# Attention scores and the softmax row maximum: the first query tile's split products are regrouped across the score bank, and the vector engine adds the parts

A Trainium2 kernel in raw Bass, reviewed for correctness before it was run.

## The reference

~~~python
import numpy as np
import jax
import jax.numpy as jnp
def _softmax(x, axis=-1):
    return jax.nn.softmax(x, axis=axis)
def _gelu(x):
    return jax.nn.gelu(x, approximate=True)
def _silu(x):
    return jax.nn.silu(x)
def _sigmoid(x):
    return jax.nn.sigmoid(x)
def _layernorm(x, axis=-1, eps=1e-05):
    m = jnp.mean(x, axis=axis, keepdims=True)
    v = jnp.var(x, axis=axis, keepdims=True)
    return (x - m) / jnp.sqrt(v + eps)
def _scatter_add(tgt, idx, src, axis=0):
    return tgt.at[idx].add(src)
def _segment_sum(src, seg, n):
    return jax.ops.segment_sum(src, seg, n)
kernel_name = 'mk_sandwich_d1_jaxref_r8_31ab17'
def setup_inputs(seed: int=0):
    np.random.seed(seed)
    _w = jnp.asarray
    def _L0_attn_setup():
        import jax, jax.numpy as jnp
        import numpy as np
        B, S, HID = (2, 256, 256)
        H, HKV, D = (16, 4, 128)
        ROPE_BASE = 1000000.0
        EPS = 1e-05
        def _layernorm(x, g, b):
            mu = jnp.mean(x, axis=-1, keepdims=True)
            var = jnp.mean(jnp.square(x - mu), axis=-1, keepdims=True)
            return (x - mu) * jax.lax.rsqrt(var + EPS) * g + b
        def _rope_tables(seq_len, dim, base):
            inv_freq = 1.0 / base ** (jnp.arange(0, dim, 2, dtype=jnp.float32) / dim)
            t = jnp.arange(seq_len, dtype=jnp.float32)
            freqs = jnp.outer(t, inv_freq)
            cos = jnp.concatenate([jnp.cos(freqs), jnp.cos(freqs)], axis=-1)
            sin = jnp.concatenate([jnp.sin(freqs), jnp.sin(freqs)], axis=-1)
            return (cos, sin)
        def _rotate_half(x):
            x1, x2 = jnp.split(x, 2, axis=-1)
            return jnp.concatenate([-x2, x1], axis=-1)
        key = jax.random.key(seed)
        k1, k2, k3 = jax.random.split(key, 3)
        return {'x': jax.random.normal(k1, (B, S, HID), dtype=jnp.float32), 'w_qkv': jax.random.normal(k2, ((H + 2 * HKV) * D, HID), dtype=jnp.float32) * 0.02, 'w_o': jax.random.normal(k3, (HID, H * D), dtype=jnp.float32) * 0.02, 'qn_g': jnp.ones((D,), jnp.float32), 'qn_b': jnp.zeros((D,), jnp.float32), 'kn_g': jnp.ones((D,), jnp.float32), 'kn_b': jnp.zeros((D,), jnp.float32)}
    _L0_attn_in = _L0_attn_setup()
    def _L0_ffn_setup():
        import jax, jax.numpy as jnp
        import numpy as np
        B, L, D = (2, 128, 256)
        E, K = (8, 2)
        H, HS = (176, 352)
        key = jax.random.key(seed)
        ks = jax.random.split(key, 9)
        s = 0.02
        return {'x': jax.random.normal(ks[0], (B, L, D), dtype=jnp.float32), 'gate_w': jax.random.normal(ks[1], (E, D), dtype=jnp.float32) * s, 'w_gate': jax.random.normal(ks[2], (E, D, H), dtype=jnp.float32) * s, 'w_up': jax.random.normal(ks[3], (E, D, H), dtype=jnp.float32) * s, 'w_down': jax.random.normal(ks[4], (E, H, D), dtype=jnp.float32) * s, 'shgate_w': jax.random.normal(ks[5], (D,), dtype=jnp.float32) * s, 'shw_gate': jax.random.normal(ks[6], (D, HS), dtype=jnp.float32) * s, 'shw_up': jax.random.normal(ks[7], (D, HS), dtype=jnp.float32) * s, 'shw_down': jax.random.normal(ks[8], (HS, D), dtype=jnp.float32) * s}
    _L0_ffn_in = _L0_ffn_setup()
    _d = {'L0_attn_x': _L0_attn_in['x'], 'L0_attn_w_qkv': _L0_attn_in['w_qkv'], 'L0_attn_w_o': _L0_attn_in['w_o'], 'L0_attn_qn_g': _L0_attn_in['qn_g'], 'L0_attn_qn_b': _L0_attn_in['qn_b'], 'L0_attn_kn_g': _L0_attn_in['kn_g'], 'L0_attn_kn_b': _L0_attn_in['kn_b'], 'L0_ffn_gate_w': _L0_ffn_in['gate_w'], 'L0_ffn_w_gate': _L0_ffn_in['w_gate'], 'L0_ffn_w_up': _L0_ffn_in['w_up'], 'L0_ffn_w_down': _L0_ffn_in['w_down'], 'L0_ffn_shgate_w': _L0_ffn_in['shgate_w'], 'L0_ffn_shw_gate': _L0_ffn_in['shw_gate'], 'L0_ffn_shw_up': _L0_ffn_in['shw_up'], 'L0_ffn_shw_down': _L0_ffn_in['shw_down']}
    _x0 = _d['L0_attn_x']
    _d['L0_attn_x'] = jax.random.normal(jax.random.fold_in(jax.random.key(seed), 1), (8, 256, 256), dtype=_x0.dtype)
    del _x0
    return _d
def reference(L0_attn_x, L0_attn_w_qkv, L0_attn_w_o, L0_attn_qn_g, L0_attn_qn_b, L0_attn_kn_g, L0_attn_kn_b, L0_ffn_gate_w, L0_ffn_w_gate, L0_ffn_w_up, L0_ffn_w_down, L0_ffn_shgate_w, L0_ffn_shw_gate, L0_ffn_shw_up, L0_ffn_shw_down):
    def _L0_attn_ref(x, w_qkv, w_o, qn_g, qn_b, kn_g, kn_b):
        import jax, jax.numpy as jnp
        import numpy as np
        B, S, HID = (2, 256, 256)
        H, HKV, D = (16, 4, 128)
        ROPE_BASE = 1000000.0
        EPS = 1e-05
        def _layernorm(x, g, b):
            mu = jnp.mean(x, axis=-1, keepdims=True)
            var = jnp.mean(jnp.square(x - mu), axis=-1, keepdims=True)
            return (x - mu) * jax.lax.rsqrt(var + EPS) * g + b
        def _rope_tables(seq_len, dim, base):
            inv_freq = 1.0 / base ** (jnp.arange(0, dim, 2, dtype=jnp.float32) / dim)
            t = jnp.arange(seq_len, dtype=jnp.float32)
            freqs = jnp.outer(t, inv_freq)
            cos = jnp.concatenate([jnp.cos(freqs), jnp.cos(freqs)], axis=-1)
            sin = jnp.concatenate([jnp.sin(freqs), jnp.sin(freqs)], axis=-1)
            return (cos, sin)
        def _rotate_half(x):
            x1, x2 = jnp.split(x, 2, axis=-1)
            return jnp.concatenate([-x2, x1], axis=-1)
        b, s, _ = x.shape
        qkv = jnp.einsum('bsh,oh->bso', x, w_qkv)
        q, k, v = jnp.split(qkv, [H * D, (H + HKV) * D], axis=-1)
        q = q.reshape(b, s, H, D).transpose(0, 2, 1, 3)
        k = k.reshape(b, s, HKV, D).transpose(0, 2, 1, 3)
        v = v.reshape(b, s, HKV, D).transpose(0, 2, 1, 3)
        q = _layernorm(q, qn_g, qn_b)
        k = _layernorm(k, kn_g, kn_b)
        cos, sin = _rope_tables(s, D, ROPE_BASE)
        q = q * cos + _rotate_half(q) * sin
        k = k * cos + _rotate_half(k) * sin
        rep = H // HKV
        k = jnp.repeat(k, rep, axis=1)
        v = jnp.repeat(v, rep, axis=1)
        scores = jnp.einsum('bhqd,bhkd->bhqk', q, k) / jnp.sqrt(jnp.float32(D))
        causal = jnp.triu(jnp.ones((s, s), dtype=bool), k=1)
        scores = jnp.where(causal, -jnp.inf, scores)
        weights = jax.nn.softmax(scores, axis=-1)
        attn = jnp.einsum('bhqk,bhkd->bhqd', weights, v)
        attn = attn.transpose(0, 2, 1, 3).reshape(b, s, H * D)
        return jnp.einsum('bsd,od->bso', attn, w_o)
    def _L0_ffn_ref(x, gate_w, w_gate, w_up, w_down, shgate_w, shw_gate, shw_up, shw_down):
        import jax, jax.numpy as jnp
        import numpy as np
        B, L, D = (2, 128, 256)
        E, K = (8, 2)
        H, HS = (176, 352)
        b, l, d = x.shape
        xf = x.reshape(-1, d)
        logits = jnp.einsum('td,ed->te', xf.astype(jnp.float32), gate_w)
        probs = jax.nn.softmax(logits.astype(jnp.float32), axis=-1)
        weights, indices = jax.lax.top_k(probs, K)
        weights = (weights / weights.sum(-1, keepdims=True)).astype(x.dtype)
        onehot = jax.nn.one_hot(indices, E, dtype=x.dtype)
        combine = jnp.einsum('tk,tke->te', weights, onehot)
        g = jnp.einsum('td,edh->teh', xf, w_gate)
        u = jnp.einsum('td,edh->teh', xf, w_up)
        h = jax.nn.silu(g) * u
        out = jnp.einsum('teh,ehd,te->td', h.astype(jnp.float32), w_down.astype(jnp.float32), combine.astype(jnp.float32))
        sgate = jax.nn.sigmoid(xf @ shgate_w)[:, None]
        sh = jax.nn.silu(xf @ shw_gate) * (xf @ shw_up) @ shw_down
        out = out + (sgate * sh).astype(jnp.float32)
        return out.astype(x.dtype).reshape(b, l, d)
    x = L0_attn_x
    x = x + _layernorm(_L0_attn_ref(_layernorm(x, axis=-1), L0_attn_w_qkv, L0_attn_w_o, L0_attn_qn_g, L0_attn_qn_b, L0_attn_kn_g, L0_attn_kn_b), axis=-1)
    x = x + _layernorm(_L0_ffn_ref(_layernorm(x, axis=-1), L0_ffn_gate_w, L0_ffn_w_gate, L0_ffn_w_up, L0_ffn_w_down, L0_ffn_shgate_w, L0_ffn_shw_gate, L0_ffn_shw_up, L0_ffn_shw_down), axis=-1)
    return x
_drawn_inputs = setup_inputs
def setup_inputs(seed=0):
    import zlib
    import numpy as np
    out = dict(_drawn_inputs(seed))
    spreads = {'L0_attn_qn_g': (1.0, 0.2),
     'L0_attn_qn_b': (0.0, 0.1),
     'L0_attn_kn_g': (1.0, 0.2),
     'L0_attn_kn_b': (0.0, 0.1)}
    factors = {}
    for name, (base, spread) in spreads.items():
        noise = np.random.default_rng([zlib.crc32(name.encode()), seed]).standard_normal(out[name].shape)
        drawn = base * np.exp(spread * noise) if base else spread * noise
        out[name] = jnp.asarray(drawn.astype(out[name].dtype))
    for name, factor in factors.items():
        out[name] = (out[name] * factor).astype(out[name].dtype)
    return out
~~~

## The kernel before

This version passed the check below.

Parts that the change does not touch are left out, as marked.

~~~python
from contextlib import ExitStack
import concourse.bass as bass
from concourse import mybir
ALU = mybir.AluOpType
ACT = mybir.ActivationFunctionType
AXX = mybir.AxisListType.X
F32 = mybir.dt.float32
F32R = mybir.dt.float32r
BF16 = mybir.dt.bfloat16
NB = 8
S = 256
HID = 256
H = 16
HKV = 4
D = 128
NE = 8
HE = 176
NHID = NE * HE + 2 * HE
CH = 384
NCH = -(-NHID // CH)
LAST = NHID - (NCH - 1) * CH
NR = 10
NT = NB * S // 128
NG = NB * HKV
NU = 2 * NG
NHEAD = NB * H
EPS = 1e-5
QKW = 640
GW = 768
class Queue:
    def __init__(self, sem):
        self.sem, self.n, self.ops, self.seen = sem, 0, [], {}
    def wait(self, *tokens):
        for tok in tokens:
# ... lines 35 to 37 left out
            if self.seen.get(id(sem), 0) < value:
                self.seen[id(sem)] = value
                self.ops.append((sem, value, None))
    def do(self, fn, signal=True):
        self.ops.append((None, 0, (fn, signal)))
        if signal:
            self.n += 1
        return (self.sem, self.n)
    def dma(self, fn, sem, value=16):
        self.ops.append((sem, -1, (fn, True)))
        return (sem, value)
    def emit(self, eng):
        for sem, value, op in self.ops:
# ... lines 51 to 58 left out
def program(nc, x_d, wqkv_d, wo_d, gb_d, gu_d, wd_d, cs_d, const_d, out_d):
    with ExitStack() as ctx:
        def sb(name, shape, dt=F32):
            return ctx.enter_context(nc.sbuf_tensor(name, shape, dt))
        def pb(name, cols):
            return ctx.enter_context(nc.psum_tensor(name, [128, cols], F32))
        def sem(name):
            return ctx.enter_context(nc.semaphore(name))
        X = sb("X", [128, NT, HID])
        WQ = sb("WQ", [128, HKV, 2, 2, GW], F32R)
        WO = sb("WO", [128, 2, H, HID], F32R)
        stage = sb("stage", [128, 6144])
        tables = sb("tables", [128, 3, 2, 5, D])
        TA, TB, TC = (tables[:, i, :, :, :] for i in range(3))
        const = sb("const", [128, 448])
        ident = const[:, 0:128]
        mask = const[:, 128:384]
        tri = const[:, 384:448]
        hT = sb("hT", [128, 2, 2, 2, S], F32R)
        hrow = sb("hrow", [128, 2, HID])
        t1 = sb("t1", [128, 3, QKW])
        t2 = sb("t2", [128, 2, QKW])
        qT = sb("qT", [128, 2, 2, 5, S], F32R)
        vh = sb("vh", [128, 4, 2, 2, D], F32R)
        P = sb("P", [128, 4, 384])
        PT = sb("PT", [128, 2, 2, 384], F32R)
# ... lines 85 to 96 left out
        lr = sb("lr", [128, 4])
        nmx = sb("nmx", [128, 4, 2])
        sums = sb("sums", [128, 4, 2])
        rinv = sb("rinv", [128, 4, 2])
# ... lines 101 to 107 left out
        pT = pb("pT", 512)
        pS = [pb("pS0", 512), pb("pS1", 512)]
        pP = pb("pP", 512)
        pA = pb("pA", 512)
        pO = pb("pO", 512)
        pe, act, dve, pool, sp = (Queue(sem(n)) for n in ("s_pe", "s_act", "s_dve", "s_pool", "s_sp"))
        s_out = sem("s_out")
        loads = []
        def load(dst, src, *after):
            s = sem(f"s_ld{len(loads)}")
            loads.append(s)
            sp.wait(*after)
            return sp.dma(lambda e: e.dma_start(dst, src), s)
        def f(ap):
            return ap.bitcast(F32)
        def mm3(out, left, right, start, stop):
            (lh, ll), (rh, rl) = left, right
            for i, (a, b) in enumerate(((lh, rh), (lh, rl), (ll, rh))):
                tok = pe.do(lambda e, a=a, b=b, i=i: e.matmul(
                    out, a, b, start=start and i == 0, stop=stop and i == 2, skip_group_check=True),
                    signal=stop and i == 2)
            return tok
        def rsqrt(src, dst, scale, *after):
            n = dst.shape[1]
            pool.wait(*after)
            a = pool.do(lambda e: e.tensor_scalar(dst, src, scale, EPS, ALU.mult, ALU.add))
            pool.wait(a, t_half)
            return pool.do(lambda e: e.tensor_tensor(dst, dst, half[:, 0:n], ALU.pow))
        d_x = {0: load(X[:, 0:2, :], x_d[:, 0:2, :])}
        d_const = load(const[:, :], const_d)
# ... lines 138 to 143 left out
        for b in range(1, NB):
            d_x[b] = load(X[:, 2 * b:2 * b + 2, :], x_d[:, 2 * b:2 * b + 2, :])
        t_half = pool.do(lambda e: e.memset(half[:, :], -0.5))
        k_st = {}
        k_h = {}
        k_hT = {}
        k_hT_pe = {}
        last_qkv = {}
        free_T = [None]
        free_A = [None]
        def ln1_stats(b):
            dve.wait(d_x[b], k_h.get(b - 1))
            for t in range(2):
                a = dve.do(lambda e, t=t: e.bn_stats(st[:, t, :], X[:, 2 * b + t, :]))
            dve.wait(a)
            for t in range(2):
                a = dve.do(lambda e, t=t: e.bn_aggr(mv[:, t, :], st[:, t, :]))
            k_st[b] = rsqrt(mv[:, 0:2, 1], lr[:, 0:2], 1.0, a)
        def ln1_apply(b):
            dve.wait(k_st[b], k_hT_pe.get(b - 1))
            for t in range(2):
                k_h[b] = dve.do(lambda e, t=t: e.tensor_scalar(
                    hrow[:, t, :], X[:, 2 * b + t, :], mv[:, t, 0:1], lr[:, t:t + 1], ALU.subtract, ALU.mult))
        def ln1_pe(b):
            pe.wait(k_h[b], d_const, free_A[0])
            for kk in range(2):
                for t in range(2):
                    p = pe.do(lambda e, kk=kk, t=t: e.transpose(
                        pA[:, kk * 256 + t * 128:kk * 256 + t * 128 + 128],
                        hrow[:, t, kk * 128:kk * 128 + 128], ident), signal=(kk == 1 and t == 1))
            k_hT_pe[b] = p
        def ln1_evac(b):
            src = pA[:, :].rearrange("p (k c) -> p k c", k=2)
            act.wait(k_hT_pe[b], last_qkv.get(b - 2))
            hi = act.do(lambda e: e.activation(hT[:, b % 2, 0, :, :], src, ACT.Copy))
            dve.wait(hi)
            k_hT[b] = free_A[0] = dve.do(lambda e: e.tensor_tensor(
                hT[:, b % 2, 1, :, :], src, f(hT[:, b % 2, 0, :, :]), ALU.subtract))
        k_wq = {}
        k_wm = {}
        k_wc = {}
        k_whi = {}
        def prep_wq_mean(g, kk, eng):
            raw = raw_q[g][:, kk, :]
            m = wmean[:, g, 5 * kk:5 * kk + 5]
            eng.wait(d_wq[g])
            if eng is act:
                for h in range(5):
                    a = act.do(lambda e, h=h: e.activation(
                        WQ[:, g, 0, kk, h * D:h * D + D], raw[:, h * D:h * D + D], ACT.Copy, scale=1.0 / D,
                        accum_out=m[:, h:h + 1]))
            else:
                a = dve.do(lambda e: e.tensor_reduce(m, raw[:, 0:QKW].rearrange("p (h d) -> p h d", h=5), AXX,
                                                     ALU.add))
                dve.wait(a)
                a = dve.do(lambda e: e.tensor_scalar(m, m, 1.0 / D, None, ALU.mult))
            k_wm[g, kk] = a
        def prep_wq_centre(g, kk, eng):
            raw = raw_q[g][:, kk, :]
            qk = raw[:, 0:QKW].rearrange("p (h d) -> p h d", h=5)
            m = wmean[:, g, 5 * kk:5 * kk + 5]
            eng.wait(k_wm[g, kk])
            k_wc[g, kk] = eng.do(lambda e: e.tensor_tensor(qk, qk, m.unsqueeze(2).to_broadcast([128, 5, D]),
                                                           ALU.subtract))
        def prep_wq_hi(g, kk):
            act.wait(k_wc[g, kk])
            k_whi[g, kk] = act.do(lambda e: e.activation(WQ[:, g, 0, kk, :], raw_q[g][:, kk, :], ACT.Copy))
        def prep_wq_lo(g, kk, eng):
            eng.wait(k_whi[g, kk], k_wc[g, kk])
            k_wq[g, kk] = eng.do(lambda e: e.tensor_tensor(WQ[:, g, 1, kk, :], raw_q[g][:, kk, :],
                                                           f(WQ[:, g, 0, kk, :]), ALU.subtract))
        k_tab = {}
        k_gain = [None]
        def prep_gain():
            pool.wait(d_gb, d_cs)
            k_gain[0] = pool.do(lambda e: e.tensor_scalar(gb[:, 0:2, :], gb[:, 0:2, :], float(D) ** -0.5, None,
                                                         ALU.mult))
        def prep_table(eng, t, which):
            def bc(ap, n):
                return ap.unsqueeze(1).to_broadcast([128, n, ap.shape[1]])
            def put(dst, tab, vec, swapped):
                for h0, n, base in ((0, 1, 2), (1, 4, 0)):
                    for z in range(2 if swapped else 1):
                        w = D // 2 if swapped else D
                        v = gb[:, base + vec, D // 2 * (1 - z):D // 2 * (1 - z) + w] if swapped else gb[:, base + vec, :]
                        a = eng.do(lambda e, h0=h0, n=n, v=v, z=z, w=w: e.tensor_tensor(
                            dst[:, h0:h0 + n, w * z:w * z + w], bc(tab[:, w * z:w * z + w], n), bc(v, n), ALU.mult))
                return a
            eng.wait(k_gain[0])
            if which == "A":
                k_tab["A", t] = put(TA[:, t, :, :], cs[:, 0, t, :], 0, False)
            elif which == "C":
                k_tab["C", t] = put(TC[:, t, :, :], cs[:, 1, t, :], 0, True)
            else:
                put(TB[:, t, :, :], cs[:, 0, t, :], 1, False)
                eng.wait(k_tab.get(("B", 1 - t)))
                a = put(ctmp[:, :, :], cs[:, 1, t, :], 1, True)
                eng.wait(a)
                k_tab["B", t] = eng.do(lambda e: e.tensor_tensor(TB[:, t, :, :], TB[:, t, :, :], ctmp[:, :, :],
                                                                 ALU.add))
        k_qkv = {}
        k_sq = {}
        k_vhi = {}
        k_v = {}
        k_t2 = {}
        k_qk = {}
        k_tr = {}
        k_ss = {}
        free_Q = [None, None]
        pv_done = {}
        parts = [(0, 512, 0, 4), (512, 768, 4, 5)]
        def qkv(u, y):
            G, t = divmod(u, 2)
            b, g = divmod(G, HKV)
            c0, c1, _, _ = parts[y]
            pe.wait(k_hT[b], free_Q[y])
            for kk in range(2):
                pe.wait(k_wq[g, kk])
                k_qkv[u, y] = mm3(pQ[:, c0:c1],
                                  [hT[:, b % 2, i, kk, t * 128:t * 128 + 128] for i in range(2)],
                                  [WQ[:, g, i, kk, c0:c1] for i in range(2)], kk == 0, kk == 1)
            last_qkv[b] = k_qkv[u, y]
        def rope_act(u, y):
            G, t = divmod(u, 2)
            z = u % 2
            _, _, h0, h1 = parts[y]
            act.wait(k_qkv[u, y], k_ss.get(u - 2), k_qk.get(u - 2))
            if y == 1:
                act.wait(pv_done.get(2 * (G - 4) + 1))
                k_vhi[u] = act.do(lambda e: e.activation(vh[:, G % 4, t, 0, :], pQ[:, QKW:GW], ACT.Copy))
            for h in range(h0, h1):
                k_sq[u, y] = act.do(lambda e, h=h: e.activation(
                    t2[:, z, h * D:h * D + D], pQ[:, h * D:h * D + D], ACT.Square, accum_out=ss[:, z, h:h + 1]))
        def rope_dve(u, y):
            G, t = divmod(u, 2)
            z, z3 = u % 2, u % 3
            _, _, h0, h1 = parts[y]
            dve.wait(k_sq[u, y], k_tab["A", t], k_tab["C", t], k_tr.get((u - 3, 1)))
            dve.do(lambda e: e.tensor_tensor(
                t1[:, z3, h0 * D:h1 * D], pQ[:, h0 * D:h1 * D],
                TA[:, t, h0:h1, :].rearrange("p h d -> p (h d)"), ALU.mult))
            src = pQ[:, h0 * D:h1 * D].rearrange("p (h s d) -> p h s d", s=2, d=64)
            dst = t2[:, z, h0 * D:h1 * D].rearrange("p (h s d) -> p h s d", s=2, d=64)
            tab = TC[:, t, h0:h1, :].rearrange("p h (s d) -> p h s d", s=2)
            for s in range(2):
                k_t2[u, y] = free_Q[y] = dve.do(lambda e, s=s: e.tensor_tensor(
                    dst[:, :, s, :], src[:, :, 1 - s, :], tab[:, :, s, :], ALU.mult))
            if y == 1:
                k_v[u] = free_Q[y] = dve.do(lambda e: e.tensor_tensor(
                    vh[:, G % 4, t, 1, :], pQ[:, QKW:GW], f(vh[:, G % 4, t, 0, :]), ALU.subtract))
        def rope_sum(u, eng):
            t = u % 2
            z, z3 = u % 2, u % 3
            k_ss[u] = rsqrt(ss[:, z, :], rs[:, z, :], 1.0 / D, k_sq[u, 0], k_sq[u, 1])
            eng.wait(k_t2[u, 0], k_t2[u, 1])
            a = eng.do(lambda e: e.tensor_tensor(t1[:, z3, :], t1[:, z3, :], t2[:, z, :], ALU.add))
            eng.wait(a, k_ss[u], k_tab["B", t])
            v3 = t1[:, z3, :].rearrange("p (h d) -> p h d", h=5)
            a = eng.do(lambda e: e.tensor_tensor(v3, v3, rs[:, z, :].unsqueeze(2).to_broadcast([128, 5, D]),
                                                 ALU.mult))
            eng.wait(a)
            k_qk[u] = eng.do(lambda e: e.tensor_tensor(v3, v3, TB[:, t, :, :], ALU.add))
        k_qT = {}
        scored = {}
        def rounds(r):
            return ((0, 3), (3, 2))[r]
        def qk_T(u, r):
            h0, n = rounds(r)
            pe.wait(k_qk[u], free_T[0])
            for i in range(n):
                k_tr[u, r] = pe.do(lambda e, i=i: e.transpose(
                    pT[:, i * 128:i * 128 + 128], t1[:, u % 3, (h0 + i) * D:(h0 + i) * D + D], ident),
                    signal=i == n - 1)
        def qk_T_evac(u, r):
            G, t = divmod(u, 2)
            h0, n = rounds(r)
            src = pT[:, 0:n * 128].rearrange("p (h c) -> p h c", h=n)
            dst = [qT[:, G % 2, i, h0:h0 + n, t * 128:t * 128 + 128] for i in range(2)]
            act.wait(k_tr[u, r], scored.get(4 * (G - 2) + 3))
            hi = act.do(lambda e: e.activation(dst[0], src, ACT.Copy))
            dve.wait(hi)
            k_qT[u, r] = free_T[0] = dve.do(lambda e: e.tensor_tensor(dst[1], src, f(dst[0]), ALU.subtract))
        k_max = {}
        k_exp = {}
        k_rinv = {}
        k_norm = {}
        k_pt = {}
        k_PThi = {}
        k_PT = {}
        k_ahi = {}
        k_aT = {}
        out_done = {}
        free_P = [None]
        free_O = [None]
        def span(t):
            return slice(128 * t, 128 * t + 128 * (t + 1))
        def scores(n):
            G, j = divmod(n, 4)
            r = 1 if j > 1 else 0
            pe.wait(k_qT[2 * G, r], k_qT[2 * G + 1, r], k_max.get(n - 2))
            for t in range(2):
                scored[n] = mm3(pS[n % 2][:, span(t)],
                                [qT[:, G % 2, i, 1 + j, t * 128:t * 128 + 128] for i in range(2)],
                                [qT[:, G % 2, i, 0, 0:128 * (t + 1)] for i in range(2)], True, True)
        def soft_max(n):
            z = n % 4
            dve.wait(scored[n], k_pt.get(n - 4), k_exp.get(n - 4), d_const)
            for t in range(2):
                k_max[n] = dve.do(lambda e, t=t: e.tensor_tensor_reduce(
                    P[:, z, span(t)], pS[n % 2][:, span(t)], mask[:, 128 * (1 - t):256], -1.0, 3e38,
                    ALU.add, ALU.min, nmx[:, z, t:t + 1]))
        def soft_exp(n):
            z = n % 4
            act.wait(k_max[n], k_rinv.get(n - 4))
            for t in range(2):
                k_exp[n] = act.do(lambda e, t=t: e.activation(
                    P[:, z, span(t)], P[:, z, span(t)], ACT.Exp,
                    bias=nmx[:, z, t:t + 1], scale=-1.0, accum_out=sums[:, z, t:t + 1]))
        def soft_rinv(n):
            z = n % 4
            dve.wait(k_exp[n], k_norm.get(n - 4))
            k_rinv[n] = dve.do(lambda e: e.reciprocal(rinv[:, z, :], sums[:, z, :]))
        def soft_norm(n):
            z = n % 4
            act.wait(k_rinv[n])
            for t in range(2):
                k_norm[n] = act.do(lambda e, t=t: e.activation(
                    P[:, z, span(t)], P[:, z, span(t)], ACT.Copy, scale=rinv[:, z, t:t + 1]))
        def probs_T(n):
            pe.wait(k_norm[n], free_P[0])
            for i in range(3):
                k_pt[n] = pe.do(lambda e, i=i: e.transpose(
                    pP[:, i * 128:i * 128 + 128], P[:, n % 4, i * 128:i * 128 + 128], ident), signal=i == 2)
        def probs_T_hi(n):
            act.wait(k_pt[n], pv_done.get(n // 2 - 1))
            k_PThi[n] = act.do(lambda e: e.activation(PT[:, 0, n % 2, :], pP[:, 0:384], ACT.Copy))
        def probs_T_lo(n):
            dve.wait(k_PThi[n])
            k_PT[n] = free_P[0] = dve.do(lambda e: e.tensor_tensor(
                PT[:, 1, n % 2, :], pP[:, 0:384], f(PT[:, 0, n % 2, :]), ALU.subtract))
        def pv(i):
            G = i // 2
            out = pA[:, :].rearrange("p (j c) -> p j c", j=2)
            pe.wait(k_PT[2 * i], k_PT[2 * i + 1], k_v[2 * G], k_v[2 * G + 1], free_A[0])
            mm3(out, [vh[:, G % 4, 0, y, :] for y in range(2)],
                [PT[:, y, :, 0:256] for y in range(2)], True, False)
            pv_done[i] = mm3(out[:, :, 128:256], [vh[:, G % 4, 1, y, :] for y in range(2)],
                             [PT[:, y, :, 256:384] for y in range(2)], False, True)
        def pv_hi(i):
            act.wait(pv_done[i], out_done.get(2 * i - 1))
            k_ahi[i] = act.do(lambda e: e.activation(aT[:, 0, :], pA[:, :], ACT.Copy))
        def pv_lo(i):
            dve.wait(k_ahi[i])
            k_aT[i] = free_A[0] = dve.do(lambda e: e.tensor_tensor(
                aT[:, 1, :], pA[:, :], f(aT[:, 0, :]), ALU.subtract))
        def out_proj(n):
            h = n % H
            pe.wait(k_aT[n // 2], k_wo[h // 2], free_O[0] if h == 0 else None)
            for t in range(2):
                c = 256 * (n % 2) + 128 * t
                out_done[n] = mm3(pO[:, 256 * t:256 * t + 256], [aT[:, y, c:c + 128] for y in range(2)],
                                  [WO[:, y, h, :] for y in range(2)], h == 0 and t == 0, t == 1)
        k_x2 = {}
        k_osb = [None]
        k_ocopy = {}
        k_fin = {}
        def finish_copy(m0, n, done, bank, free):
            act.wait(done, k_osb[0], k_tab["B", 1])
            k_ocopy[m0] = free[0] = act.do(lambda e: e.activation(
                osb[:, 0:n, :], bank[:, 0:256 * n].rearrange("p (t c) -> p t c", t=n), ACT.Copy))
        def finish_stats(m0, n):
            dve.wait(k_ocopy[m0], k_osb[0])
            for t in range(n):
                a = dve.do(lambda e, t=t: e.bn_stats(st[:, 2 + t, :], osb[:, t, :]))
            dve.wait(a)
            for t in range(n):
                a = dve.do(lambda e, t=t: e.bn_aggr(mv[:, 2 + t, :], st[:, 2 + t, :]))
            k_fin[m0] = rsqrt(mv[:, 2:2 + n, 1], lr[:, 2:2 + n], 1.0, a)
        def finish_add(m0, n):
            dve.wait(k_fin[m0])
            for t in range(n):
                a = dve.do(lambda e, t=t: e.tensor_scalar(
                    osb[:, t, :], osb[:, t, :], mv[:, 2 + t, 0:1], lr[:, 2 + t:3 + t], ALU.subtract, ALU.mult))
            dve.wait(a)
            k_osb[0] = dve.do(lambda e: e.tensor_tensor(X[:, m0:m0 + n, :], X[:, m0:m0 + n, :], osb[:, 0:n, :],
                                                        ALU.add))
            for t in range(n):
                k_x2[m0 + t] = k_osb[0]
        k_wo = {}
        d_wo = [None]
        wo_raw = stage[:, 0:H * HID]
        ln1_stats(0)
        prep_gain()
        prep_wq_mean(0, 0, dve)
        prep_wq_mean(0, 1, act)
        prep_wq_centre(0, 0, dve)
        prep_wq_hi(0, 0)
        ln1_apply(0)
        ln1_pe(0)
        prep_wq_centre(0, 1, dve)
        prep_wq_hi(0, 1)
        prep_wq_lo(0, 0, pool)
        ln1_evac(0)
        prep_wq_lo(0, 1, dve)
        prep_wq_mean(1, 0, act)
        prep_wq_mean(1, 1, act)
        prep_table(dve, 0, "A")
        prep_table(dve, 0, "C")
        prep_table(pool, 1, "A")
        prep_table(pool, 1, "C")
        prep_wq_centre(1, 0, dve)
        prep_wq_centre(1, 1, dve)
        prep_table(pool, 0, "B")
        def prep_early(s):
            if s == 1:
                prep_wq_hi(1, 0)
                prep_wq_hi(1, 1)
                prep_wq_lo(1, 0, dve)
            if s == 2:
                prep_table(pool, 1, "B")
                prep_wq_lo(1, 1, dve)
            for g, s0 in ((2, 2), (3, 6)):
                if s in (s0, s0 + 1):
                    prep_wq_mean(g, s - s0, act)
                if s == s0 + 2:
                    prep_wq_centre(g, 0, dve)
                    prep_wq_centre(g, 1, dve)
                if s in (s0 + 2, s0 + 3):
                    prep_wq_hi(g, s - s0 - 2)
                if s in (s0 + 3, s0 + 4):
                    prep_wq_lo(g, s - s0 - 3, dve)
        def prep_wo(i):
            r = slice(2 * i * HID, 2 * i * HID + 2 * HID)
            hi, lo = (WO[:, y, 2 * i:2 * i + 2, :].rearrange("p h c -> p (h c)") for y in range(2))
            dve.wait(d_wo[0])
            a = dve.do(lambda e: e.tensor_copy(hi, wo_raw[:, r]))
            dve.wait(a)
            k_wo[i] = dve.do(lambda e: e.tensor_tensor(lo, wo_raw[:, r], f(hi), ALU.subtract))
        width = [min(CH, NHID - c * CH) for c in range(NCH)]
        ngate = [width[c] + (NR if c == NCH - 1 else 0) for c in range(NCH)]
        cols = [ngate[c] + width[c] for c in range(NCH)]
        gu_at = [2 * sum(cols[:c]) for c in range(NCH)]
        tiles = [-(-w // 128) for w in width]
        owner = []
        for c in range(NCH):
            edges = sorted({c * CH, c * CH + width[c]} | {
                e for e in [HE * i for i in range(NE + 1)] if c * CH < e < c * CH + width[c]})
            owner.append([(a - c * CH, b - c * CH, min(a // HE, NE)) for a, b in zip(edges, edges[1:])])
        USE = [NCH - 1] + list(range(NCH - 1))
        wd_at = {c: sum(tiles[k] for k in USE[:i]) for i, c in enumerate(USE)}
        t_flat = tables[:, :, :, :, :].rearrange("p v t h d -> p (v t h d)")
        gu_raw = {c: stage[:, 0:2 * cols[c]] for c in USE[:3]}
        gu_raw[USE[3]] = t_flat[:, 0:2 * CH * 2]
        gu_raw[USE[4]] = t_flat[:, 4 * CH:8 * CH]
        wd_raw = stage[:, 4 * CH:4 * CH + sum(tiles) * HID]
        gu_w = {}
        for i, c in enumerate(USE):
            home = (WQ[:, i, :, :, :].rearrange("p i k c -> p (i k c)") if i < HKV else
                    qT[:, :, :, :, :].rearrange("p a i h c -> p (a i h c)"))
            gu_w[c] = home[:, 0:4 * cols[c]].rearrange("p (i k c) -> p i k c", i=2, k=2)
        wd_w = WO[:, :, :, :].rearrange("p i h c -> p i (h c)")
        k_gu = {}
        d_gu = {}
        def load_gu(c, *after):
            d_gu[c] = load(gu_raw[c], gu_d[:, gu_at[c]:gu_at[c] + 2 * cols[c]], *after)
        k_ghi = {}
        def gu_part(c, part, parts):
            n = 2 * cols[c] // parts
            r = slice(part * n, part * n + n)
            return [gu_raw[c][:, r]] + [gu_w[c][:, i].rearrange("p k c -> p (k c)")[:, r] for i in range(2)]
        def prep_gu_hi(c, part, parts, after):
            raw, hi, _ = gu_part(c, part, parts)
            dve.wait(d_gu[c], after)
            k_ghi[c] = dve.do(lambda e: e.tensor_copy(hi, raw))
        def prep_gu_lo(c, eng, part, parts):
            raw, hi, lo = gu_part(c, part, parts)
            eng.wait(k_ghi[c])
            k_gu[c] = eng.do(lambda e: e.tensor_tensor(lo, raw, f(hi), ALU.subtract))
        k_wd = {}
        def prep_wd(c):
            r = slice(wd_at[c] * HID, (wd_at[c] + tiles[c]) * HID)
            act.wait(d_wd, out_done[NHEAD - H + wd_at[c] + tiles[c] - 1])
            hi = act.do(lambda e: e.activation(wd_w[:, 0, r], wd_raw[:, r], ACT.Copy))
            pool.wait(hi)
            k_wd[c] = pool.do(lambda e: e.tensor_tensor(wd_w[:, 1, r], wd_raw[:, r], f(wd_w[:, 0, r]), ALU.subtract))
        k_st2 = {}
        k_h2row = {}
        k_h2T = {}
        k_h2 = {}
        k_up_last = {}
        def ln2_stats(m):
            dve.wait(k_x2[m], k_h2row.get(m - 1), k_h[NB - 1])
            a = dve.do(lambda e: e.bn_stats(st[:, 0, :], X[:, m, :]))
            dve.wait(a)
            a = dve.do(lambda e: e.bn_aggr(mv[:, 0, :], st[:, 0, :]))
            k_st2[m] = rsqrt(mv[:, 0:1, 1], lr[:, 0:1], 1.0, a)
        def ln2_apply(m):
            dve.wait(k_st2[m], k_h2T.get(m - 1), k_hT_pe[NB - 1])
            k_h2row[m] = dve.do(lambda e: e.tensor_scalar(hrow[:, 0, :], X[:, m, :], mv[:, 0, 0:1], lr[:, 0:1],
                                                          ALU.subtract, ALU.mult))
        def h2(m, kk):
            return [hT[:, m // 2 % 2, i, kk, 128 * (m % 2):128 * (m % 2) + 128] for i in range(2)]
        def ln2_T(m):
            pe.wait(k_h2row[m], free_A[0])
            for kk in range(2):
                k_h2T[m] = pe.do(lambda e, kk=kk: e.transpose(
                    pA[:, kk * 128:kk * 128 + 128], hrow[:, 0, kk * 128:kk * 128 + 128], ident), signal=kk == 1)
            src = pA[:, 0:256].rearrange("p (k c) -> p k c", k=2)
            dst = [hT[:, m // 2 % 2, i, :, 128 * (m % 2):128 * (m % 2) + 128] for i in range(2)]
            act.wait(k_h2T[m], k_up_last.get(m - 4), last_qkv[NB - 2 + min(m // 2, 1)])
            hi = act.do(lambda e: e.activation(dst[0], src, ACT.Copy))
            dve.wait(hi)
# ... lines 556 to 561 left out
        def router_rank(m):
# ... lines 563 to 571 left out
            dve.wait(a)
            a = dve.do(lambda e: e.tensor_tensor(rg[:, :, :], rg[:, :, :], re[:, :, :], ALU.add))
            dve.wait(a)
            k_sel[m] = dve.do(lambda e: e.tensor_reduce(rk[:, z, :], rg[:, :, :], AXX, ALU.add))
        def router_arg(m):
            z = m % 2
# ... lines 578 to 581 left out
            dve.wait(a)
            a = dve.do(lambda e: e.tensor_reduce(rw[:, 8:9], rw[:, 0:8], AXX, ALU.add))
            dve.wait(a)
            k_arg[m] = dve.do(lambda e: e.tensor_scalar(rp[:, z, 0:8], rp[:, z, 0:8], 2.0, rw[:, 8:9], ALU.mult,
# ... lines 586 to 598 left out
        NQ = len(seq)
# ... lines 600 to 607 left out
        sgb = [t2[:, z, 0:CH] for z in range(2)]
        gu_ps = [(pQ[:, 0:512], pQ[:, 512:1024]), (pS[0], pS[1])]
        k_up = {}
        k_act = {}
# ... lines 612 to 615 left out
        def up(q):
            m, c = seq[q]
            pe.wait(k_h2[m], k_gu[c], k_act.get(q - 2), k_l.get(seq[q - 2][0]) if q > 1 else None)
            if q < 2:
                pe.wait(free_Q[0], free_Q[1], k_max[NHEAD - 1], k_max[NHEAD - 2])
            for y, (c0, c1) in enumerate(((0, ngate[c]), (ngate[c], cols[c]))):
                for kk in range(2):
                    p = mm3(gu_ps[q % 2][y][:, 0:c1 - c0], h2(m, kk),
                            [gu_w[c][:, i, kk, c0:c1] for i in range(2)], kk == 0, kk == 1)
            k_up[q] = p
# ... lines 626 to 649 left out
        def act_T(q):
            m, c = seq[q]
            z, n = q % 2, tiles[c]
            pe.wait(k_act[q], k_pad.get(q), free_T[0])
            for i in range(n):
                p = pe.do(lambda e, i=i: e.transpose(pT[:, i * 128:i * 128 + 128],
                                                     actb[z][:, i * 128:i * 128 + 128], ident), signal=i == n - 1)
            k_at[q] = p
            act.wait(p, k_down.get(q - 2), pv_done[NHEAD // 2 - (5, 1)[z]])
# ... lines 659 to 662 left out
        def down(q):
            m, c = seq[q]
            bank, free = ((pP, free_P), (pO, free_O))[m % 2]
            pe.wait(k_AT[q], k_wd[c], free[0] if c == NCH - 1 else None)
            for i in range(tiles[c]):
                r = (wd_at[c] + i) * HID
                k_down[q] = mm3(bank[:, 0:256], [aTb[q % 2][:, y, i * 128:i * 128 + 128] for y in range(2)],
                                [wd_w[:, y, r:r + HID] for y in range(2)],
                                c == NCH - 1 and i == 0, i == tiles[c] - 1)
# ... lines 672 to 680 left out
        def seq_last(q, first):
            return first <= q < NQ and seq[q][1] == NCH - 1
        def ffn(q):
            if q < NQ:
# ... lines 685 to 713 left out
        LS = 8
        LATE = LS + 6
        FFN = {136: ((up, 0),), 137: ((hidden, 0),), 138: ((up, 1),), 139: ((act_T, 0), (hidden, 1)),
               140: ((up, 2), (router, 0)), 141: ((act_T, 1), (hidden, 2), (down, 0)),
               142: ((up, 3), (act_T, 2), (hidden, 3), (router_rank, 1), (down, 1))}
        WOS = [10, 14, 16, 18, 20, 22, 24, 26]
        QFIRST = 7
        ON_DVE = (0,)
        WD = [128, 131, 134, 137, 140]
        for s in range(NHEAD + LATE + 2):
            def head(lag):
                return 0 <= s - LS - lag < NHEAD
            tu, tr = divmod(s - 5, 2)
            n = s - LS
# ... lines 728 to 746 left out
            if head(0):
                scores(n)
                soft_max(n)
            if QFIRST <= s < 2 * NU:
# ... lines 751 to 796 left out
            for i, s0, after in ((2, 127, k_qkv.get((2 * (NG - 2) + 1, 1))), (3, 132, k_qkv.get((2 * NG - 1, 1))),
                                 (4, 136, scored.get(NHEAD - 1))):
                if s0 <= s < s0 + 4:
                    prep_gu_hi(USE[i], s - s0, 4, after)
# ... lines 801 to 830 left out
        def _(e):
            pe.emit(e)
def kernel(**inputs):
    import numpy as np
# ... lines 835 to 839 left out
    i = np.arange(128)
    mask = np.where(i[None, :] > i[:, None], f32(-2e38), f32(0)).astype(f32)
    e = np.arange(8)
    tri = np.broadcast_to((e[None, :] < e[:, None]).astype(f32).reshape(1, 64), (128, 64))
# ... lines 844 to 862 left out
    def dense(routed, shared):
        return np.concatenate([routed.transpose(1, 0, 2).reshape(HID, NE * HE), shared], axis=1)
    wg = dense(a["ffn_w_gate"], a["ffn_shw_gate"])
    wu = dense(a["ffn_w_up"], a["ffn_shw_up"])
    gu = []
    for c in range(NCH):
        r = slice(c * CH, min(c * CH + CH, NHID))
        w = np.concatenate([wg[:, r]] + ([router] if c == NCH - 1 else []) + [wu[:, r]], axis=1)
        gu.append(w.reshape(2, 128, -1).transpose(1, 0, 2).reshape(128, -1))
# ... lines 872 to 876 left out
    arrays = {
        "x": x, "wqkv": wqkv, "wo": wo, "gb": gb, "gu": gu, "wd": wd, "cs": cs,
        "const": np.concatenate([ident, 0 * mask, mask, tri], axis=1),
    }
    arrays = {f"in_{k}": np.ascontiguousarray(v) for k, v in arrays.items()}
    nc = bacc.Bacc("TRN2", target_bir_lowering=False, num_devices=1)
    args = [nc.dram_tensor(k, v.shape, F32, kind="ExternalInput").ap() for k, v in arrays.items()]
    args.append(nc.dram_tensor("out", (128, NT, HID), F32, kind="ExternalOutput").ap())
    program(nc, *args)
    r = run_bass_kernel_spmd(nc, [arrays], core_ids=[0])
    return r.results[0]["out"].transpose(1, 0, 2).reshape(NB, S, HID)
~~~

## The change

For the first query tile of each head, the high part of q is multiplied against the high and low parts of k in one 256-column matmul. The low-q by high-k product is then accumulated onto the first half, so two matmuls replace three narrow ones. The second query tile moves to columns 256:512 of the same PSUM bank. The vector engine adds the separate low-k partial to the causal mask in SBUF, then feeds that sum to the fused add-and-reduce that yields the negated scores and their maximum.

~~~diff
--- before.py
+++ after.py
@@ -340,19 +340,26 @@
         def scores(n):
             G, j = divmod(n, 4)
             r = 1 if j > 1 else 0
             pe.wait(k_qT[2 * G, r], k_qT[2 * G + 1, r], k_max.get(n - 2))
-            for t in range(2):
-                scored[n] = mm3(pS[n % 2][:, span(t)],
-                                [qT[:, G % 2, i, 1 + j, t * 128:t * 128 + 128] for i in range(2)],
-                                [qT[:, G % 2, i, 0, 0:128 * (t + 1)] for i in range(2)], True, True)
+            q = [[qT[:, G % 2, i, 1 + j, t * 128:t * 128 + 128] for i in range(2)] for t in range(2)]
+            out = pS[n % 2]
+            pe.do(lambda e: e.matmul(out[:, 0:256], q[0][0], qT[:, G % 2, :, 0, 0:128], start=True, stop=True,
+                                     skip_group_check=True), signal=False)
+            pe.do(lambda e: e.matmul(out[:, 0:128], q[0][1], qT[:, G % 2, 0, 0, 0:128], start=False, stop=True,
+                                     skip_group_check=True), signal=False)
+            scored[n] = mm3(out[:, 256:512], q[1], [qT[:, G % 2, i, 0, 0:256] for i in range(2)], True, True)
         def soft_max(n):
             z = n % 4
+            ps = pS[n % 2]
             dve.wait(scored[n], k_pt.get(n - 4), k_exp.get(n - 4), d_const)
-            for t in range(2):
-                k_max[n] = dve.do(lambda e, t=t: e.tensor_tensor_reduce(
-                    P[:, z, span(t)], pS[n % 2][:, span(t)], mask[:, 128 * (1 - t):256], -1.0, 3e38,
-                    ALU.add, ALU.min, nmx[:, z, t:t + 1]))
+            a = dve.do(lambda e: e.tensor_tensor(P[:, z, span(0)], ps[:, 128:256], mask[:, 128:256], ALU.add))
+            def reduce(t, scores, addend):
+                return dve.do(lambda e: e.tensor_tensor_reduce(
+                    P[:, z, span(t)], scores, addend, -1.0, 3e38, ALU.add, ALU.min, nmx[:, z, t:t + 1]))
+            reduce(1, ps[:, 256:512], mask[:, 0:256])
+            dve.wait(a)
+            k_max[n] = reduce(0, ps[:, 0:128], P[:, z, span(0)])
         def soft_exp(n):
             z = n % 4
             act.wait(k_max[n], k_rinv.get(n - 4))
             for t in range(2):
~~~

## The check

The check is the build for the chip, then a run in the instruction-level simulator with its race detector on. The run must end, and the outputs must be finite and agree with the reference within bounds. The ways it can end:

A. it passes
B. a data race: two accesses to the same memory (SBUF, PSUM or DRAM) that nothing orders, a PSUM bank conflict among them
C. a semaphore race: a wait that different increments can meet, or an increment or clear that is not ordered with a wait and can change what the wait sees
D. deadlock or hang: instructions wait on each other for ever, whether the build finds the cycle, the simulator stops, or the run times out
E. NaN or inf turns up in an output or on the way
F. wrong values: finite, but they differ from the reference by more than the check allows
G. a read of memory that was never written or still holds another tile's data, or an access out of bounds
H. the build refuses the kernel: no space, an operand or instruction that the hardware rules do not allow, or a check of the builder such as low-precision accumulation
I. the chip stops the program with an error

## The review, before the run

**PSUM bank layout and written-bits.** `pS[n % 2]` is 512 fp32 columns, exactly one 2 KiB bank. The new writes are 0:256 (start), 0:128 (no start) and 256:512 (`mm3`, start on its first matmul).

The Trainium skill's PSUM page says a starting matmul clears the written bits of the whole bank but leaves the data. The order therefore matters:
- The first matmul sets the bits on 0:256, so the second adds onto 0:128.
- The third clears the bits only after 0:256 is complete, and nothing accumulates there again.

The second matmul uses `start=False` after a `stop=True`. `out_proj` already does this on `pO` from one h to the next, also with `skip_group_check=True`. All 512 columns are written before any is read.

**Algebra.** Columns 0:128 hold qh·kh + ql·kh and columns 128:256 hold qh·kl. Together these are the same three products as the old `mm3`. `qT[:, G % 2, :, 0, 0:128]` walks the hi/lo axis first, so kl does land in 128:256.

**Masks and sign.**
- `mask[:, 128:256]` is the causal block and `mask[:, 0:128]` is zero, so both tiles get the slices they had before.
- The first add leaves kl part + mask, without negation. The reduce gives −(scores + that) with a minimum, which matches `scale=-1.0` and `bias=nmx` in `soft_exp`.
- Masked entries stay near ±2e38, which is finite and below 3e38.

**Vector engine ordering.** `a` writes `P[:, z, span(0)]`, and `reduce(0, ...)` reads it and overwrites it in place. `dve.wait(a)` stands between them. The skill's VectorE page says that pipeline drain does not make a same-engine read-after-write safe.

`reduce(1, ...)` touches P columns 128:384 and `nmx[..., 1]`, which are disjoint from `a`. Each vector instruction has one PSUM input, and the other is SBUF (`mask` or `P`).

**Reuse of P, nmx and pS.**
- `dve.wait(scored[n], k_pt.get(n - 4), k_exp.get(n - 4), d_const)` still precedes every write to the slot.
- `k_max[n]` is now the token of tile 0's reduce, which is issued last. It covers all three vector reads of the bank.
- `scores(n+2)` waits on `k_max`, `soft_exp` waits on it, and `up` waits on `k_max[NHEAD - 1]` and `k_max[NHEAD - 2]` before taking `pS`.

**Counts.** Each head adds one vector increment. Tokens come from `self.n`, so later values shift consistently. The two new matmuls use `signal=False`. `scored[n]` comes from the last PE instruction of the head, and matmuls complete in order. No new cross-engine wait exists, so no cycle can form.

**qT dependences.** The k head (index 0) is evacuated in round 0. The PE waits on `k_qT[2 * G, r]` and `k_qT[2 * G + 1, r]`. The vector low-part write follows the scalar high-part write, so both halves are ready.

For j = 0 and 1, round 1 may still be writing heads 3 and 4. Their high halves lie between the two runs of the new strided read, and neither half overlaps it. A detector using bounding ranges would object. It would already have objected to `ln2_T`, whose strided `hT` write for odd m encloses columns that `up` of the even m reads, with no ordering visible between them. The earlier version passed.

**Closures.** `reduce` binds `t`, `scores` and `addend` per call. `q`, `out`, `G`, `ps` and `z` are not rebound.

**Least trusted place.** `e.matmul(out[:, 0:256], q[0][0], qT[:, G % 2, :, 0, 0:128], ...)` pairs a 2-D output [128, 256] with a 3-D moving operand [128, 2, 128]. `pv` uses a strided 3-D moving operand of the same type, but reshapes its output to match.

Element counts agree at 256, within the 512 limit. An access pattern per operand is all the hardware needs. Only a strict shape comparison in the builder would refuse it, and no such rule is shown.

**Numerics.** Only the order of fp32 additions changes, and no product is dropped.

Chances: A 0.83, B 0.04, C 0.01, D 0.01, E 0.01, F 0.04, G 0.01, H 0.05, I 0.00.

Forecast: A

## The result

The version passed the check.

## Why

**Accumulation in the score bank.** All of one head's scores share the 512-column bank `pS[n % 2]`, and the PE issues in program order.
- The first matmul starts on `out[:, 0:256]`. It clears the bank's written-bits, writes qh·kh to 0:128 and qh·kl to 128:256, and sets the bits there.
- The second, on `out[:, 0:128]` with `start=False`, finds its bits set and adds ql·kh.
- Only then does `mm3(out[:, 256:512], ...)` start. It clears the whole bank's bits again but leaves the data, and nothing adds to 0:256 afterwards.

Had the `mm3` stood between the first two, or had the second carried `start=True`, ql·kh would have overwritten qh·kh. That gives finite wrong scores.

**Three products, two places.** `qT[:, G % 2, :, 0, 0:128]` runs the high half, then the low half, so 128:256 holds the kl product. The element count is 2 × 128 = 256, equal to the output's columns. The pass shows that the build accepts the 2-D output with this 3-D operand.

**The extra vector step.** `a` writes `ps[:, 128:256]` plus the causal block into `P[:, z, span(0)]`. `reduce(0, ...)` then adds `ps[:, 0:128]` to it, after `dve.wait(a)`. Without that wait no semaphore would order the read after the write; only `reduce(1, ...)` would stand between them on the engine.

The detour through SBUF also keeps each instruction to one PSUM input. A vector instruction given both halves from PSUM reads the second as zeros on trn2.

**The mask is added once.** Tile 0 gets `mask[:, 128:256]` inside `a`, and `reduce(0, ...)` takes P as its addend. Adding the mask again would give about −4e38, beyond fp32's range, hence infinity. With one addition the masked values stay near 2e38 in size, and `ALU.min` starts from 3e38.

**Release of the bank and of P.** `reduce(1, ...)` is issued before `reduce(0, ...)`, and `k_max[n]` is the token of the latter. That count is reached only when all three vector instructions of the head have completed. Three waits in the code shown rest on it:
- `k_max.get(n - 2)` in `scores`, before the bank is written again;
- `act.wait(k_max[n], ...)` in `soft_exp`;
- the waits in `up` on the last two heads.

Had tile 0's reduce been issued last but the token taken from tile 1's, the PE could write the bank and the scalar engine read P during that reduce. The entry wait `dve.wait(scored[n], k_pt.get(n - 4), k_exp.get(n - 4), d_const)` stands before `a`, the slot's new first writer.

**Reads of qT.** Both halves of head 0 are finished by `k_qT[2 * G, r]` and `k_qT[2 * G + 1, r]`, since the low half is written after the high half. Reuse of the slot waits on `scored.get(4 * (G - 2) + 3)`, and the unsignalled matmuls precede that token on the PE.

**Not settled.** For j of 0 or 1 the strided read passes over the high halves of heads 3 and 4, which round 1 may be writing. The bytes do not overlap. The schedule's lines are partly left out, so the pass does not show that the two were ever in flight together. No variant with a wait or flag removed is shown; the slips above are not run. Neither is any timing. The scores stream 1152 moving columns per head as before, in five matmuls instead of six, and the vector engine gains one instruction.

## On a chip

No chip run is shown. The bank-wide clear, the add where the bit is set and the one-PSUM-input limit are stated for trn2 by the Trainium skill's page "PSUM — Partial Sum Buffer", and the code keeps to them. How closely the chip's products of `F32R` operands match the simulator's rests on nothing shown.

## The review in hindsight

The forecast was right. Two steps decided it. One followed the written-bits through the matmuls in issue order: "The third clears the bits only after 0:256 is complete, and nothing accumulates there again." The other noticed that `k_max[n]` moved to the reduce issued last, so that it "covers all three vector reads of the bank."

The least trusted place, the 2-D output with a 3-D moving operand, was fairly chosen: no matmul shown gave a precedent for mismatched shapes, and the code shown did not settle it.

One step stayed thin. The review says that `reduce(0, ...)` "reads it and overwrites it in place", and closes only the wait on `a`. It does not ask whether an instruction may write over its own input. The code offers support: `finish_add` writes `X` over itself with `tensor_tensor` on the vector engine, and the earlier version passed. There the overwritten operand is the first input and the instruction has no reduction, so the precedent is close but not exact.

The argument about bounding ranges leaned on `ln2_T` and `up`, whose relative timing lies partly in left-out lines. The stronger point was the one made first: the bytes do not overlap.

## What to carry to other kernels

When partial products are regrouped in one PSUM bank, list the matmuls in issue order and mark each start: it clears the written-bits of the whole bank in the 32-partition quadrants it writes, so every accumulation there must be complete before the next start. When a consumer is split into several instructions on one engine, check that the token others wait on belongs to the one issued last. When two PSUM partials must be added on the vector engine, take one through SBUF, wait between the write and the read, and make sure that a mask is added only once.
